# A change to a kernel

A Trainium2 kernel in Tile for eight cores. Each change is traced through the code before it is run; then its result is given, and at the end why.

## The inputs

From the reference program:

~~~python
kernel_name = 'mk_conv_preact_d2_conv_nchw512_53fb84'
~~~

The reference program's inputs, by name, type and shape, before any split over the cores:

~~~text
x: bfloat16 [8, 512, 64, 64]
L0_conv_w_q: bfloat16 [512, 512]
L0_conv_w_off1: bfloat16 [64]
L0_conv_b_off1: bfloat16 [64]
L0_conv_w_off2: bfloat16 [2, 64]
L0_conv_w_kv: bfloat16 [1024, 512]
L0_conv_w_out: bfloat16 [512, 512]
L0_conv_b_out: bfloat16 [512]
L1_conv_conv_w: bfloat16 [32, 512]
L1_conv_conv_b: bfloat16 [32]
L1_conv_dw_w: bfloat16 [32, 1, 3, 3]
L1_conv_dw_b: bfloat16 [32]
L1_conv_fc1_w: bfloat16 [256, 1024]
L1_conv_fc1_b: bfloat16 [256]
L1_conv_fc2_w: bfloat16 [1024, 256]
L1_conv_fc2_b: bfloat16 [1024]
L1_conv_de_w: bfloat16 [32, 1, 3, 3]
L1_conv_de_b: bfloat16 [32]
L1_conv_out_w: bfloat16 [512, 32]
L1_conv_out_b: bfloat16 [512]
~~~

## The kernel

This version passes the check below. Parts that the changes do not touch are left out, as marked.

~~~python
import contextlib
import numpy as np
from concourse import mybir, bass
from concourse.libnrt import (
    PhysicalAddress,
    get_dma_mask_from_physical,
    logical_to_physical_core_id,
)
BF = mybir.dt.bfloat16
F32 = mybir.dt.float32
U32 = mybir.dt.uint32
ACT = mybir.ActivationFunctionType
OP = mybir.AluOpType
AX = mybir.AxisListType
POOL = mybir.EngineType.Pool
NC_ = 8
GROUPS = [list(range(8))]
def input_shard_spec():
    return {}
class Plan:
    caps = {"xc": 5, "S": 2, "P": 4, "Z": 1, "rz": 3, "O": 2, "att": 2, "W": 1, "fo": 4}
    hop = 0.2
    haste = 30.0
    comm = 6.5
    gate = {1: [("On", 2, 3)], 2: [("On", 4, 3), ("out", 0, 0)], 7: [("out", 4, 2)]}
    turn = {"Sp": 1, "Zp": 2, "Op": 2, "H2q": 3}
    def __init__(self, nb, step):
# ... lines 28 to 39 left out
        for n in reversed(self.topo()):
            o = self.ops[n]
            level[n] = o[1] + max(
                [level[c] + (0.0 if c[0] == n[0] else o[4] + self.hop) for c in self.succ[n]], default=o[4]
            )
        self.prio = {n: n[1] * step - level[n] - self.haste * (n[0][0] in "HT") for n in self.ops}
    def topo(self):
        nd = {n: len(o[2]) for n, o in self.ops.items()}
        out = [n for n, k in nd.items() if k == 0]
        for n in out:
            for c in self.succ[n]:
                nd[c] -= 1
                if nd[c] == 0:
                    out.append(c)
        return out
    def add(self, n, engine, length, deps, take=None, post=0.0, until=()):
        self.ops[n] = [engine, length, list(deps), take, post]
        if take:
            self.frees[take, n] = list(until)
    def sample(self, b, nb):
        def o(kind, *a):
            return (kind, b) + a
        add, R4 = self.add, range(4)
        add(o("X"), "SP", 0.6, [], "xc", 3.0, [o("T3e", t) for t in R4])
        for m in R4:
            for jt in range(2):
# ... lines 66 to 104 left out
    def order(self):
# ... lines 106 to 116 left out
        while len(out) < len(self.ops):
            best = None
            for n in ready:
                eng, _, _, take, _ = self.ops[n]
                t = max(engine[eng], earliest[n])
                if eng == "PE" and self.turn.get(n[0], 0) != tiling:
                    t += 0.1
                if take and len(rings[take]) >= self.caps[take]:
                    t0 = freed.get((take, rings[take][-self.caps[take]]))
                    if t0 is None:
                        continue
                    t = max(t, t0)
                if best is None or (t, self.prio[n]) < best[:2]:
                    best = (t, self.prio[n], n)
            t, _, n = best
# ... lines 132 to 139 left out
            for key in owner.get(n, ()):
                last[key] = max(last.get(key, 0.0), end + post + self.hop)
                left[key] -= 1
                if left[key] == 0:
                    freed[key] = last[key]
            for c in self.succ[n]:
                lat = 0.0 if c[0] == n[0] else post + (self.hop if self.ops[c][0] != eng else 0.13)
                earliest[c] = max(earliest[c], end + lat)
                nd[c] -= 1
                if nd[c] == 0:
                    ready.append(c)
        self.end = max(engine.values())
        return out
def kernel(tc, ins, outs):
    nc = tc.nc
    out = outs[0]
    oc_view = out.rearrange("b c h w -> b c (h w)")
    ins = {n: h[:] for n, h in ins.items()}
    x = ins["x"]
    pid = nc.partition_id()
    tabs = [nc.dram_tensor(f"tab{m}", [8192, 64], BF) for m in range(4)]
    ident_np = np.eye(128, dtype=np.float32)
    blk = np.kron(np.eye(8, dtype=np.float32), np.full((16, 16), 1.0 / 16.0, np.float32))
    ident_d = nc.inline_tensor(ident_np)
    blk_d = nc.inline_tensor(blk)
    jj = np.arange(256)
    basep = np.zeros((128, 2, 2), np.float32)
    for jt in range(2):
        for p in range(128):
            j = jt * 128 + p
            basep[p, jt, 0] = (j // 16) * 64.0 / 15.0 - 0.5
            basep[p, jt, 1] = (j % 16) * 64.0 / 15.0 - 0.5
    base_full = np.broadcast_to(basep[:, :, None, None, :], (128, 2, 4, 2, 2)).reshape(128, 32).copy()
    base_d = nc.inline_tensor(base_full)
    goff = np.zeros((128, 2, 4, 2), np.float32)
    goff[:, :, :, 1] = 1.0
    goff_d = nc.inline_tensor(goff.reshape(128, 16).copy())
    msk_np = np.ones((8, 128), np.float32)
    msk_np[7, :] = 0.0
    msk_d = nc.inline_tensor(msk_np)
    with (
        tc.sbuf_pool(name="cst", bufs=1) as cst,
        tc.psum_pool(name="ps", bufs=2) as ps,
        contextlib.ExitStack() as stack,
    ):
        pa = stack.enter_context(tc.sbuf_pool(name="pa", bufs=1))
        wrk = pa
        nc.scalar.preload_act_table_set("natural_log_exp_and_others")
        def psS():
            return ps.tile([128, 1024], F32, name="S", tag="S")
        def psO():
            return ps.tile([128, 512], F32, name="O", tag="O")
        def psZ():
            return ps.tile([128, 512], F32, name="Z", tag="Z", bufs=1)
        def psW():
            return ps.tile([128, 512], F32, name="W", tag="W", bufs=1)
        ident_f = pa.tile([128, 128], F32, name="ident_f")
        nc.scalar.dma_start(out=ident_f[:], in_=ident_d[:])
        blk_f = cst.tile([128, 128], F32, name="blk_f")
        nc.scalar.dma_start(out=blk_f[:], in_=blk_d[:])
        xf = cst.tile([128, 4, 4096], BF, name="xf")
        xs = x[bass.ds(pid, 1)].rearrange("b (k p) h w -> p (b k) (h w)", p=128)
        wq_n = pa.tile([128, 4, 512], BF, name="wq_n")
        for k in range(4):
            for h in range(2):
                nc.sync.dma_start(out=xf[:, k, h * 2048 : h * 2048 + 2048], in_=xs[:, k, h * 2048 : h * 2048 + 2048])
        nc.sync.dma_start(out=wq_n[:], in_=ins["L0_conv_w_q"].rearrange("(t p) c -> p t c", p=128))
        woff1 = pa.tile([128, 1], F32, name="woff1")
        boff1 = pa.tile([128, 1], F32, name="boff1")
        w2b = pa.tile([128, 4], F32, name="w2b")
# ... lines 210 to 219 left out
        base_t = pa.tile([128, 32], F32, name="base_t")
        nc.sync.dma_start(out=base_t[:], in_=base_d[:])
        goff_t = pa.tile([128, 16], F32, name="goff_t")
        nc.sync.dma_start(out=goff_t[:], in_=goff_d[:])
        wkv_n = pa.tile([128, 8, 512], BF, name="wkv_n")
        nc.sync.dma_start(out=wkv_n[:], in_=ins["L0_conv_w_kv"].rearrange("(t p) c -> p t c", p=128))
        wo_n = pa.tile([128, 4, 512], BF, name="wo_n")
        nc.sync.dma_start(out=wo_n[:], in_=ins["L0_conv_w_out"].rearrange("(t p) c -> p t c", p=128))
        convw_n = pa.tile([32, 512], BF, name="convw_n")
        nc.sync.dma_start(out=convw_n[:], in_=ins["L1_conv_conv_w"])
        outw_n = pa.tile([128, 4, 32], BF, name="outw_n")
# ... lines 231 to 233 left out
        f1_n = pa.tile([128, 2, 160], BF, name="f1_n")
# ... lines 235 to 237 left out
        f2a_n = pa.tile([128, 256], BF, name="f2a_n")
        f2b_n = pa.tile([32, 256], BF, name="f2b_n")
        nc.sync.dma_start(out=f2a_n[:], in_=ins["L1_conv_fc2_w"][bass.ds(n0, 128), :])
        nc.sync.dma_start(out=f2b_n[:], in_=ins["L1_conv_fc2_w"][bass.ds(n1, 32), :])
        mask = cst.tile([128, 1], F32, name="mask")
        nc.sync.dma_start(out=mask[:], in_=msk_d[bass.ds(pid, 1), :].rearrange("o p -> p o"))
        f2brow = cst.tile([128, 160], BF, name="f2brow")
# ... lines 245 to 247 left out
        dwb = cst.tile([32, 1], F32, name="dwb")
        nc.gpsimd.dma_start(out=dwb[:], in_=ins["L1_conv_dw_b"].unsqueeze(1))
        dww = pa.tile([128, 9], BF, name="dww")
# ... lines 251 to 254 left out
        dew = pa.tile([128, 9], BF, name="dew")
        outb = cst.tile([128, 4], F32, name="outb")
        bout = cst.tile([128, 4], F32, name="bout")
        f1b = cst.tile([128, 2], F32, name="f1b")
        convb = cst.tile([32, 1], F32, name="convb")
        deb = cst.tile([32, 1], BF, name="deb")
# ... lines 261 to 269 left out
        ident = cst.tile([128, 128], BF, name="ident")
        nc.vector.tensor_copy(ident[:], ident_f[:])
        blk2_f = cst.tile([128, 128], F32, name="blk2_f")
        nc.vector.tensor_scalar(blk2_f[:], blk_f[:], 1.0 / 4096.0, None, op0=OP.mult)
        ones = cst.tile([128, 64], BF, name="ones")
        nc.gpsimd.memset(ones[:], 1.0)
        wkvT = pa.tile([128, 4, 1024], BF, name="wkvT")
        woT = cst.tile([128, 4, 512], BF, name="woT")
        flip = [0]
        def evac(dst, src):
            flip[0] ^= 1
            if flip[0]:
                nc.vector.tensor_copy(dst, src)
            else:
                nc.scalar.copy(dst, src)
        def transpose_weight(dst, src, t0):
            pt = ps.tile([128, 2048], BF, name="TS", tag="S")
            for k in range(4):
                for t in range(4):
                    nc.tensor.transpose(
                        pt[:, k * 512 + t * 128 : k * 512 + t * 128 + 128],
                        src[:, t0 + t, k * 128 : k * 128 + 128],
                        ident[:],
                    )
            for k in (0, 2):
                (nc.scalar.copy if k else nc.vector.tensor_copy)(
                    dst[:, k : k + 2, t0 * 128 : t0 * 128 + 512],
                    pt[:, k * 512 : k * 512 + 1024].rearrange("p (k o) -> p k o", k=2),
                )
# ... lines 299 to 302 left out
        wqp = ps.tile([128, 2048], BF, name="TS", tag="S")
# ... lines 304 to 308 left out
        NB = 5
        st_b = pa.tile([128, 4, NB, 6], F32, name="st_b")
        mv = cst.tile([128, 4, 2], F32, name="mv")
        sa = cst.tile([128, 4], F32, name="sa")
        sq = cst.tile([128, 4], F32, name="sq")
        ND = NB * 512
        for k in range(4):
            for s in range(NB):
                nc.vector.bn_stats(st_b[:, k, s, :], xf[:, k, s * 512 : s * 512 + 512])
            junk = pa.tile([128, 4096 - ND], BF, name="junk", bufs=1)
            nc.scalar.activation(junk[:], xf[:, k, ND:], ACT.Copy, accum_out=sa[:, k : k + 1])
            junk2 = pa.tile([128, 4096 - ND], BF, name="junk2", tag="junk", bufs=1)
            nc.scalar.activation(junk2[:], xf[:, k, ND:], ACT.Square, accum_out=sq[:, k : k + 1])
            nc.vector.bn_aggr(mv[:, k, :], st_b[:, k].rearrange("p s d -> p (s d)"))
        me = cst.tile([128, 2, 4], F32, name="me")
        tmp4 = cst.tile([128, 4], F32, name="tmp4")
# ... lines 325 to 331 left out
        def group_norm(me_ap, ab, eps, wrk):
            pg = psW()
            nc.tensor.matmul(pg[:, 0:8], lhsT=blk_f[:], rhs=me_ap, start=True, stop=True)
            gs = wrk.tile([128, 2, 4], F32, name="gs")
            nc.vector.tensor_copy(gs[:].rearrange("p a b -> p (a b)"), pg[:, 0:8])
            t1 = wrk.tile([128, 4], F32, name="t1")
            nc.vector.tensor_tensor(t1[:], gs[:, 0, :], gs[:, 0, :], op=OP.mult)
            nc.vector.scalar_tensor_tensor(t1[:], gs[:, 1, :], eps, t1[:], op0=OP.add, op1=OP.subtract)
            nc.scalar.activation(t1[:], t1[:], ACT.Ln)
            nc.scalar.activation(ab[:, 0, :], t1[:], ACT.Exp, scale=-0.5)
            nc.vector.scalar_tensor_tensor(ab[:, 1, :], gs[:, 0, :], -1.0, ab[:, 0, :], op0=OP.mult, op1=OP.mult)
            return gs
        ab1 = cst.tile([128, 2, 4], F32, name="ab1")
        cwT = cst.tile([128, 4, 32], BF, name="cwT")
        cb = cst.tile([128, 4], F32, name="cb")
        owp = cst.tile([128, 4, 512], BF, name="owp")
        f1a = cst.tile([128, 256], BF, name="f1a")
        f1e = cst.tile([32, 256], BF, name="f1e")
        f2T = cst.tile([128, 2, 160], BF, name="f2T")
        tap = pa.tile([128, 4], F32, name="tap")
# ... lines 352 to 364 left out
        diag = cst.tile([128, 9, 32], BF, name="diag")
# ... lines 366 to 372 left out
        cws = [cst.tile([128, 4, 64], BF, name=f"cws{i}") for i in range(2)]
        for i in range(2):
            nc.gpsimd.memset(cws[i][:], 0.0)
        ybz = [cst.tile([128, 1], F32, name=f"ybz{i}") for i in range(2)]
        for i in range(2):
            nc.gpsimd.memset(ybz[i][:], 0.0)
        ypad = [cst.tile([128, 10, 66], BF, name=f"ypad{i}") for i in range(2)]
        ystk = [cst.tile([128, 4, 32], BF, name=f"ystk{i}") for i in range(2)]
        for i in range(2):
            nc.gpsimd.memset(ypad[i][:], 0.0)
            nc.gpsimd.memset(ystk[i][:], 0.0)
        def prep_rest():
            pt = ps.tile([128, 512], BF, name="T", tag="W", bufs=1)
            for k in range(4):
                nc.tensor.transpose(pt[:, k * 32 : k * 32 + 32], convw_n[:, k * 128 : k * 128 + 128], ident[0:32, 0:32])
            nc.vector.tensor_copy(cwT[:].rearrange("p a b -> p (a b)"), pt[:, 0:128])
            ow_rep = pa.tile([128, 4, 4, 32], BF, name="ow_rep")
            nc.vector.tensor_copy(ow_rep[:], outw_n[:].unsqueeze(2).broadcast_to([128, 4, 4, 32]))
            pt = ps.tile([128, 512], BF, name="T", tag="W", bufs=1)
            for t in range(4):
                nc.tensor.transpose(pt[:, t * 128 : t * 128 + 128], ow_rep[:, t].rearrange("p s c -> p (s c)"), ident[:])
            ow4 = pa.tile([128, 512], BF, name="ow4")
            nc.vector.tensor_copy(ow4[:], pt[:])
            pb = psW()
            for t in range(4):
                nc.tensor.matmul(
                    pb[:, t : t + 1], lhsT=ow4[0:32, t * 128 : t * 128 + 128], rhs=deb[:], start=True, stop=True
                )
            nc.vector.tensor_tensor(cb[:], pb[:, 0:4], outb[:], op=OP.add)
            for ph in range(4):
                nc.vector.tensor_scalar(owp[:, ph, :], ow4[:], tap[:, ph : ph + 1], None, op0=OP.mult)
            pt = ps.tile([128, 512], BF, name="T", tag="W", bufs=1)
            for t in range(2):
                nc.tensor.transpose(pt[:, t * 128 : t * 128 + 128], f1_n[:, t, 0:128], ident[:])
                nc.tensor.transpose(pt[0:32, 256 + t * 128 : 256 + t * 128 + 128], f1_n[:, t, 128:160], ident[:])
            nc.vector.tensor_copy(f1a[:], pt[:, 0:256])
            nc.vector.tensor_scalar(f1e[:], pt[0:32, 256:512], mask[0:32, :], None, op0=OP.mult)
            pt = ps.tile([128, 512], BF, name="T", tag="W", bufs=1)
            for t in range(2):
                nc.tensor.transpose(pt[:, t * 160 : t * 160 + 128], f2a_n[:, t * 128 : t * 128 + 128], ident[:])
                nc.tensor.transpose(
                    pt[:, t * 160 + 128 : t * 160 + 160], f2b_n[:, t * 128 : t * 128 + 128], ident[0:32, 0:32]
                )
            ptv = pt[:, 0:320].rearrange("p (t n) -> p t n", t=2)
            nc.vector.tensor_copy(f2T[:, :, 0:128], ptv[:, :, 0:128])
            nc.vector.tensor_scalar(f2T[:, :, 128:160], ptv[:, :, 128:160], mask[:], None, op0=OP.mult)
            nc.vector.tensor_scalar(f2brow[:, 128:160], f2brow[:, 128:160], mask[:], None, op0=OP.mult)
        kvT = pa.tile([128, 2, 512], BF, name="kvT")
        kvf = pa.tile([128, 4, 256], BF, name="kvf")
        qall = cst.tile([128, 4, 8, 512], BF, name="qall")
        qcs = [qall[:, m] for m in range(4)]
        qts, gats = {}, {}
        def q_table(m, tbs, first=False):
            if 0 in tbs:
                qts[m] = pa.tile([128, 32, 128], BF, name="qt", bufs=4)
            qt = qts[m]
            tv = tabs[m][:].rearrange("(p t g) c -> p (t g c)", p=128, g=2)
            for tb in tbs:
                pS = psS()
                for t in range(8):
                    tt = tb * 8 + t
                    for k in range(4):
                        nc.tensor.matmul(
                            pS[:, t * 128 : t * 128 + 128],
                            lhsT=xf[:, k, tt::32],
                            rhs=wqs[:, k, m * 128 : m * 128 + 128],
                            start=(k == 0),
                            stop=(k == 3),
                        )
                if first:
                    pbr = psZ()
                    for m in range(4):
                        nc.tensor.matmul(
                            pbr[:, m * 128 : m * 128 + 128],
                            lhsT=bqr[:, m : m + 1].broadcast_to([128, 128]),
                            rhs=ident_f[:],
                            start=True,
                            stop=True,
                        )
                    nc.vector.tensor_copy(brep[:], pbr[:])
                nc.vector.tensor_tensor(
                    qt[:, tb * 8 : tb * 8 + 8, :],
                    pS[:].rearrange("p (t c) -> p t c", t=8),
                    brep[:, m * 128 : m * 128 + 128].unsqueeze(1).broadcast_to([128, 8, 128]),
                    op=OP.add,
                )
                if tb % 2 or tb > 1:
                    lo, hi = (0 if tb == 1 else tb * 1024), tb * 1024 + 1024
                    nc.sync.dma_start(out=tv[:, lo:hi], in_=qt[:].rearrange("p t c -> p (t c)")[:, lo:hi])
        def q_gather(m):
            gat = pa.tile([128, 2, 2, 2, 3, 64], BF, name="gat", bufs=2)
            for jt in range(2):
                for g in range(2):
                    for r in range(2):
                        q = ((jt * 4 + m) * 2 + g) * 2 + r
                        nc.gpsimd.indirect_dma_start(
                            gat[:, jt, g, r].rearrange("p a c -> p (a c)"),
                            None,
                            tabs[m][:],
                            bass.IndirectOffsetOnAxis(ap=idx[:, q : q + 1], axis=0),
                        )
            gats[m] = gat
        def q_sum(m, jts=(0, 1)):
            gat = gats[m]
            for jt in jts:
                q0 = (jt * 4 + m) * 2
                wv = wc[:, q0 : q0 + 2].rearrange("p g r c -> p (g r) c").unsqueeze(3).broadcast_to([128, 4, 2, 64])
                pr = pa.tile([128, 2, 4, 64], BF, name="pr", bufs=2)
                nc.vector.tensor_tensor(
                    pr[:].rearrange("p g (r a) c -> p (g r) a c", a=2),
                    gat[:, jt, :, :, 0:3:2, :].rearrange("p g r a c -> p (g r) a c"),
                    wv,
                    op=OP.mult,
                )
                h2 = pa.tile([128, 2, 2, 64], BF, name="h2", bufs=2)
                nc.vector.tensor_tensor(h2[:], pr[:, :, 0:2, :], pr[:, :, 2:4, :], op=OP.add)
                nc.vector.tensor_tensor(
                    kvT[:, jt, m * 128 : m * 128 + 128].rearrange("p (g c) -> p g c", g=2),
# ... lines 491 to 494 left out
        def q_feats(m):
            pt = ps.tile([128, 512], BF, name="T", tag="W", bufs=1)
            for jt in range(2):
                nc.tensor.transpose(
                    pt[:, jt * 128 : jt * 128 + 128], kvT[:, jt, m * 128 : m * 128 + 128], ident[:]
                )
            nc.vector.tensor_copy(kvf[:, m, :], pt[:, 0:256])
        qss = {}
        def q_turn(m, half):
            if half == 0:
                qss[m] = pa.tile([128, 8, 512], BF, name="qs", bufs=4)
            qv = qss[m][:].rearrange("c r (p t) -> c t (r p)", t=32)
            pt = ps.tile([128, 2048], BF, name="TS", tag="S")
            for tt in range(16):
                nc.tensor.transpose(pt[:, tt * 128 : tt * 128 + 128], qts[m][:, half * 16 + tt, :], ident[:])
            cp = nc.vector.tensor_copy if m == 1 or (m, half) == (3, 0) else nc.scalar.copy
            for tb in range(2 * half, 2 * half + 2):
                cp(
                    qv[:, tb * 8 : tb * 8 + 8, :],
                    pt[:, (tb % 2) * 1024 : (tb % 2) * 1024 + 1024].rearrange("c (t p) -> c t p", t=8),
                )
        def q_send(m, cc):
            cc.remote_dma_broadcast_einops(qcs[m], qss[m][:], remote_sem=cc.sems[m], rearrange="R P S F -> S P R F")
        kv_mine = cst.tile([128, 4, 512], BF, name="kv_mine")
        pkv = {}
        def kv_part(m):
            if m == 0:
                pkv["v"] = psS()
            pv = pkv["v"]
            if m == 2 or m == 3:
                pk = psS()
                ks = (0, 1, 2) if m == 2 else (3,)
            for jt in range(2):
                nc.tensor.matmul(
                    pv[:, jt * 512 : jt * 512 + 512],
                    lhsT=kvf[:, m, jt * 128 : jt * 128 + 128],
                    rhs=wkvT[:, m, 512:1024],
                    start=(m == 0),
                    stop=(m == 3),
                )
            if m == 3:
                nc.scalar.copy(
                    kv_mine[:, :, 256:512].rearrange("p m (t c) -> p t m c", t=2),
                    pv[:].rearrange("p (t m c) -> p t m c", t=2, m=4),
                )
            if m < 2:
                return
            for ot in range(4):
                for k in ks:
                    nc.tensor.matmul(
                        pk[:, ot * 256 : ot * 256 + 256],
                        lhsT=wkvT[:, k, ot * 128 : ot * 128 + 128],
                        rhs=kvf[:, k, :],
                        start=(k == ks[0]),
                        stop=(k == ks[-1]),
                    )
            if m == 2:
                pkv["k"] = pa.tile([128, 1024], F32, name="kpart", tag="tg")
                nc.scalar.mul(pkv["k"][:], pk[:], 0.125)
            else:
                nc.vector.scalar_tensor_tensor(
                    kv_mine[:, :, 0:256],
                    pk[:].rearrange("p (m j) -> p m j", m=4),
                    0.125,
                    pkv["k"][:].rearrange("p (m j) -> p m j", m=4),
                    op0=OP.mult,
                    op1=OP.add,
                )
        wqs = pa.tile([128, 4, 512], BF, name="wqs")
        nm2 = pa.tile([128, 4, 2], BF, name="nm2")
        bqr = pa.tile([128, 4], F32, name="bqr")
        brep = pa.tile([128, 512], F32, name="brep")
        bq = pa.tile([128, 4], F32, name="bq")
        nmf = pa.tile([128, 4], F32, name="nmf")
        xds = xf[:].rearrange("p k (h w) -> p k h w", w=64)
        tg = pa.tile([128, 4, 256], F32, name="tg")
        with tc.manual_schedule():
            gs1 = group_norm(me[:].rearrange("p a b -> p (a b)"), ab1, 1e-5, pa)
            for i in range(5):
                nc.tensor.matmul(warm[:], lhsT=ident[:], rhs=xf[:, 3, i * 512 : i * 512 + 512], start=True, stop=True)
            for k in range(4):
                src = wqp[:, k * 512 : k * 512 + 512]
                if k >= 2:
                    nc.scalar.activation(wqs[:, k, :], src, ACT.Copy, scale=ab1[:, 0, k : k + 1])
                else:
                    nc.vector.tensor_scalar(wqs[:, k, :], src, ab1[:, 0, k : k + 1], None, op0=OP.mult)
            nc.vector.tensor_scalar(nmf[:], gs1[:, 0, :], -1.0, None, op0=OP.mult)
            nc.vector.tensor_copy(nm2[:, :, 0], nmf[:])
            nc.vector.tensor_tensor(nm2[:, :, 1], nmf[:], nm2[:, :, 0], op=OP.subtract)
            pqs = []
            for m2 in range(2):
                pq = psO()
                pqs.append(pq)
                for mm in range(2):
                    m = m2 * 2 + mm
                    for k in range(4):
# ... lines 591 to 596 left out
                        )
            pbq = psW()
            for m in range(4):
                for k in range(4):
# ... lines 601 to 607 left out
            nc.vector.tensor_reduce(
                out=bqr[:], in_=pbq[:, 0:8].rearrange("p (m t) -> p m t", t=2), op=OP.add, axis=AX.X
            )
            nc.vector.tensor_scalar(bq[:], bqr[:], woff1[:], boff1[:], op0=OP.mult, op1=OP.add)
# ... lines 612 to 619 left out
        seen = pa.tile([1, 4, 8], BF, name="seen")
# ... lines 621 to 623 left out
        ):
# ... lines 625 to 632 left out
            off = pa.tile([128, 32], F32, name="off")
            th = nc.scalar.activation(off[:], po[:, 0:32], ACT.Tanh)
            pl = nc.scalar.preload_act_table_set("natural_log_exp_and_others")
            tc.add_manual_dep(
# ... lines 637 to 641 left out
            pp = pa.tile([128, 32], F32, name="pp")
            nc.vector.scalar_tensor_tensor(pp[:], off[:], 4.0 * 64.0 / 15.0, base_t[:], op0=OP.mult, op1=OP.add)
            fl = pa.tile([128, 32], F32, name="fl")
# ... lines 645 to 648 left out
            idf = pa.tile([128, 16, 2], F32, name="idf")
# ... lines 650 to 652 left out
            idx = pa.tile([128, 32], U32, name="idx")
# ... lines 654 to 656 left out
            wt = pa.tile([128, 2, 32], F32, name="wt")
            nc.vector.tensor_tensor(wt[:, 0, :], fl[:], pp[:], op=OP.subtract)
            nc.vector.tensor_scalar(wt[:, 1, :], wt[:, 0, :], 1.0, None, op0=OP.add)
            wneg = pa.tile([128, 2, 32], F32, name="wneg")
            nc.vector.tensor_scalar(wneg[:], wt[:], -1.0, None, op0=OP.mult)
            nc.vector.tensor_tensor(wt[:], wt[:], wneg[:], op=OP.max)
            nc.vector.tensor_scalar(wt[:], wt[:], -1.0, 1.0, op0=OP.mult, op1=OP.add)
            nc.vector.tensor_scalar(wt[:], wt[:], 0.0, None, op0=OP.max)
            wtv = wt[:].rearrange("p n (q d) -> p n q d", d=2)
            wc = pa.tile([128, 16, 2, 2], BF, name="wc")
            for r in range(2):
                for c in range(2):
                    nc.vector.tensor_tensor(wc[:, :, r, c], wtv[:, r, :, 0], wtv[:, c, :, 1], op=OP.mult)
            q_table(1, [0, 1, 2, 3])
            q_gather(1)
# ... lines 672 to 681 left out
            for m in (0, 2):
                for half in range(2):
                    q_turn(m, half)
                    q_turn(m + 1, half)
                q_send(m, cc)
                q_send(m + 1, cc)
                if m == 0:
                    q_sum(2)
            transpose_weight(wkvT, wkv_n, 0)
            transpose_weight(wkvT, wkv_n, 4)
            for m in range(3):
                q_feats(m)
            for m in range(3):
                kv_part(m)
            q_sum(3)
            q_feats(3)
            kv_part(3)
            for m in range(4):
                cc.wait_inc(cc.sems[m], 16, acquire=[qcs[m]])
        xkv = xf[:].rearrange("p m (b n) -> p m b n", n=512)
        with (
            tc.collective(replica_groups=GROUPS, shared_outs=[xf[:]], sems=4) as cc,
            tc.manual_schedule(),
        ):
            for m in range(4):
                if m > 1:
                    nc.gpsimd.tensor_copy(seen[:, m, :], xkv[0:1, m - 2, :, 0])
                cc.remote_dma_broadcast_einops(
                    xkv[:, m], kv_mine[:, m, :], remote_sem=cc.sems[m], repeat="R p f -> S p R f"
                )
                cc.wait_inc(cc.sems[m], 16, acquire=[xkv[:, m]])
            transpose_weight(woT, wo_n, 0)
            prep_rest()
        stack.close()
        wrk = stack.enter_context(tc.sbuf_pool(name="pb", bufs=2, reuse_waits="tile"))
        NST = 7
        stg = [wrk.tile([128, 7, 512], BF, name=f"stg{i}", bufs=1) for i in range(NST)]
        yas = [wrk.tile([128, 8, 64], F32, name=f"ya{i}", bufs=1) for i in range(4)]
        salls = [wrk.tile([128, 8, 8], F32, name=f"sall{i}", bufs=1) for i in range(8)]
        late = [t[:, :, b : b + 2, :] for b in (1, 3, 5) for t in (xkv, qall[:])]
        slots = [[t[:, r - 1, :] for r in range(1, 8)] for t in stg]
        slots += [[t[:, r // 2, r % 2, :] for r in range(1, 8)] for t in late]
        whole = [t[:] for t in stg] + late
        T = {}
        odma, copied, normed = [], {}, {}
        NB = Plan.caps
        def after(later, earlier, why):
            tc.add_manual_dep(
                later.ins,
                earlier.ins.name,
                mybir.DependencyInfo(mybir.DependencyClass.Sync, mybir.DependencyReason.DATA),
                reason=why,
            )
        def X(b):
            T["x", b] = xc = wrk.tile([128, 4, 512], BF, name="xc", bufs=NB["xc"])
            nc.sync.dma_start(
                out=xc[:], in_=x[b].rearrange("(k p) h w -> p k (h w)", p=128)[:, :, bass.ds(pid * 512, 512)]
            )
        def Sp(b, m, jt):
            T["S", b, m, jt] = pS = psS()
            for h in range(2):
                nc.tensor.matmul(
                    pS[:, h * 512 : h * 512 + 512],
                    lhsT=xkv[64 * h : 64 * h + 64, m, b, jt * 128 : jt * 128 + 128],
                    rhs=qcs[m][64 * h : 64 * h + 64, b, :],
                    start=True,
                    stop=True,
                )
        def Se(b, m, jt):
            if jt == 0:
                T["P", b, m] = wrk.tile([128, 2, 2, 512], BF, name="P", bufs=NB["P"])
            P, pS = T["P", b, m], T.pop(("S", b, m, jt))
            nc.scalar.activation(P[:, jt].rearrange("p a b -> p (a b)"), pS[:], ACT.Exp)
        def Zp(b, m):
            T["Z", b, m] = pZ = psZ()
            P = T["P", b, m]
            for jt in range(2):
                for h in range(2):
                    nc.tensor.matmul(
                        pZ[64 * h : 64 * h + 64, :],
                        lhsT=ones[:],
                        rhs=P[:, jt, h, :],
                        start=(jt == 0),
                        stop=(jt == 1),
                    )
        def Zl(b, m):
            pZ = T.pop(("Z", b, m))
            lz = wrk.tile([128, 512], F32, name="lz", bufs=1)
            nc.scalar.activation(lz[:], pZ[:], ACT.Ln)
            T["rz", b, m] = rz = wrk.tile([128, 512], F32, name="rz", bufs=NB["rz"])
            nc.scalar.activation(rz[:], lz[:], ACT.Exp, scale=-1.0)
        def Op(b, m):
            T["O", b, m] = pO = psO()
            P = T["P", b, m]
            for jt in range(2):
                for h in range(2):
                    v0 = 256 + jt * 128 + h * 64
                    nc.tensor.matmul(
                        pO[64 * h : 64 * h + 64, :],
                        lhsT=xkv[:, m, b, v0 : v0 + 64],
                        rhs=P[:, jt, h, :],
                        start=(jt == 0),
                        stop=(jt == 1),
                    )
        def On(b, m):
            if m == 0:
                T["att", b] = wrk.tile([128, 4, 512], BF, name="att", bufs=NB["att"])
            pO, rz = T.pop(("O", b, m)), T.pop(("rz", b, m))
            normed[b, m] = nc.vector.tensor_tensor(T["att", b][:, m, :], pO[:], rz[:], op=OP.mult)
        def Wp(b, ot):
            T["w", b, ot] = pw = psO()
            for m in range(4):
                nc.tensor.matmul(
                    pw[:],
                    lhsT=woT[:, m, ot * 128 : ot * 128 + 128],
                    rhs=T["att", b][:, m, :],
                    start=(m == 0),
                    stop=(m == 3),
                )
        def We(b, ot):
            if ("st", b) not in T:
                T["st", b] = wrk.tile([128, 2, 4], F32, name="st", bufs=8)
            pw, x2 = T.pop(("w", b, ot)), T["x", b]
            nc.vector.scalar_tensor_tensor(
                x2[:, ot, :],
                pw[:],
                bout[:, ot : ot + 1],
                x2[:, ot, :],
                op0=OP.add,
                op1=OP.add,
                accum_out=T["st", b][:, 0, ot : ot + 1],
            )
        def sq(b, ot):
            x2, acc = T["x", b][:, ot, :], T["st", b][:, 1, ot : ot + 1]
            jk = wrk.tile([128, 512], BF, name=f"jk{ot % 2}", bufs=1)
            if ot % 2 == 0:
                nc.scalar.activation(jk[:], x2, ACT.Square, accum_out=acc)
            else:
                nc.vector.scalar_tensor_tensor(jk[:], x2, 1.0, x2, op0=OP.mult, op1=OP.mult, accum_out=acc)
        def Ws(b):
            sall = salls[b]
            cc.remote_dma_broadcast_einops(
                sall[:], T["st", b][:].rearrange("p a b -> p (a b)"), remote_sem=cc.sems[b], repeat="R p f -> S p R f"
            )
            cc.wait_inc(cc.sems[b], 16, acquire=[sall[:]])
        def H1a(b):
            T["me", b] = me2 = wrk.tile([128, 8], F32, name="me2", bufs=4)
            nc.vector.tensor_reduce(out=me2[:], in_=salls[b][:].rearrange("p r f -> p f r"), op=OP.add, axis=AX.X)
        def H1p(b):
            T["pg", b] = pg = psW()
            nc.tensor.matmul(pg[:, 0:8], lhsT=blk2_f[:], rhs=T["me", b][:], start=True, stop=True)
        def H1e(b):
            pg = T["pg", b]
            T["gs", b] = gs = wrk.tile([128, 2, 4], F32, name="gs", bufs=4)
            nc.vector.tensor_copy(gs[:].rearrange("p a b -> p (a b)"), pg[:, 0:8])
            T["t1", b] = t1 = wrk.tile([128, 4], F32, name="t1", bufs=4)
            nc.vector.tensor_tensor(t1[:], gs[:, 0, :], gs[:, 0, :], op=OP.mult)
            nc.vector.scalar_tensor_tensor(t1[:], gs[:, 1, :], 1e-5, t1[:], op0=OP.add, op1=OP.subtract)
        def H1n(b):
            t1 = T["t1", b]
            T["rstd", b] = rstd = wrk.tile([128, 4], F32, name="rstd", bufs=4)
            nc.scalar.activation(t1[:], t1[:], ACT.Ln)
            nc.scalar.activation(rstd[:], t1[:], ACT.Exp, scale=-0.5)
        def H1c(b):
            rstd, gs, cw = T["rstd", b], T["gs", b], cws[b % 2]
            T["nm", b] = nm = wrk.tile([128, 4], BF, name="nm", bufs=4)
            nc.vector.scalar_tensor_tensor(nm[:], gs[:, 0, :], -1.0, rstd[:], op0=OP.mult, op1=OP.mult)
            nc.vector.tensor_tensor(cw[:, :, 0:32], cwT[:], rstd[:].unsqueeze(2).broadcast_to([128, 4, 32]), op=OP.mult)
        def H2p(b):
            pg, nm = T["pg", b], T["nm", b]
            for k in range(4):
                nc.tensor.matmul(
                    pg[0:32, 8:9], lhsT=cwT[:, k, :], rhs=nm[:, k : k + 1], start=(k == 0), stop=(k == 3)
                )
        def H2y(b):
            nc.vector.tensor_tensor(ybz[b % 2][0:32, :], T.pop(("pg", b))[0:32, 8:9], convb[:], op=OP.add)
        def H2q(b):
            T["py", b] = py = psW()
            for k in range(4):
                c0 = 64 * (k % 2)
                nc.tensor.matmul(
                    py[c0 : c0 + 64, :],
                    lhsT=cws[b % 2][:, k, :],
                    rhs=T["x", b][:, k, :],
                    start=(k < 2),
                    stop=(k >= 2),
                )
        def H2e(b):
            py = T.pop(("py", b))
            nc.vector.tensor_scalar(
                ypad[b % 2][:, 1:9, 1:65], py[:].rearrange("p (h w) -> p h w", w=64), ybz[b % 2][:], None, op0=OP.add
            )
# ... lines 874 to 887 left out
        def H3e(b):
            pd = T.pop(("pd", b))
            T["ydc", b] = ydc = wrk.tile([32, 160], BF, name="ydc")
            nc.vector.tensor_scalar(ydc[:, 0:128], pd[0:32, 0:128], dwb[:], None, op0=OP.add)
            nc.vector.tensor_copy(ydc[:, 128:160], pd[0:32, 128:160])
        def H4p(b):
            ydc = T["ydc", b]
            T["pt", b] = pt = ps.tile([128, 512], BF, name="T", tag="W", bufs=1)
            nc.tensor.transpose(pt[:, 0:32], ydc[:, 0:128], ident[0:32, 0:32])
            nc.tensor.transpose(pt[0:32, 32:64], ydc[:, 128:160], ident[0:32, 0:32])
        def H4e(b):
            pt = T.pop(("pt", b))
            T["yd", b] = yd = wrk.tile([128, 2, 32], BF, name="yd")
            nc.vector.tensor_copy(yd[:, 0, :], pt[:, 0:32])
            nc.vector.tensor_copy(yd[0:32, 1, :], pt[0:32, 32:64])
        def H5p(b):
            yd = T["yd", b]
            T["p1", b] = p1 = psW()
            for t in range(2):
                c0 = t * 128
                nc.tensor.matmul(
                    p1[:, t * 32 : t * 32 + 32], lhsT=f1a[:, c0 : c0 + 128], rhs=yd[:, 0, :], start=True, stop=False
                )
                nc.tensor.matmul(
                    p1[:, t * 32 : t * 32 + 32], lhsT=f1e[:, c0 : c0 + 128], rhs=yd[0:32, 1, :], start=False, stop=True
                )
        def H5e(b):
            T["y1", b] = y1 = wrk.tile([128, 64], F32, name="y1", bufs=4)
            nc.vector.tensor_copy(y1[:], T.pop(("p1", b))[:, 0:64])
        def H5s(b):
            ya = yas[b % 4]
            cc.remote_dma_broadcast_einops(ya[:], T["y1", b][:], remote_sem=cc.sems[8 + b], repeat="R p f -> S p R f")
            for d in copied.get((b - 2, 0) if b < 7 else (4, 2), []) + [normed[at] for at in ((2, 3), (4, 3)) if at == (2 * b, 3)]:
                after(cc.last_trigger, d, "slots free")
            cc.wait_inc(cc.sems[8 + b], 16, acquire=[ya[:]])
        def T2a(b):
            ysum = wrk.tile([128, 64], F32, name="ysum")
            nc.vector.tensor_reduce(out=ysum[:], in_=yas[b % 4][:].rearrange("p r f -> p f r"), op=OP.add, axis=AX.X)
            T["yr", b] = yr = wrk.tile([128, 2, 4, 32], BF, name="yr")
            for t in range(2):
                nc.vector.tensor_scalar(
                    yr[:, t],
                    ysum[:, t * 32 : t * 32 + 32].unsqueeze(1).broadcast_to([128, 4, 32]),
                    f1b[:, t : t + 1],
                    None,
                    op0=OP.add,
                )
        def T2p(b):
            yr = T["yr", b]
            T["p2", b] = p2 = psW()
            for t in range(2):
                nc.tensor.matmul(
                    p2[:, 0:160],
                    lhsT=yr[:, t].rearrange("p s c -> p (s c)"),
                    rhs=f2T[:, t, :],
                    start=(t == 0),
                    stop=(t == 1),
                )
        def T2e(b):
            yk = ystk[b % 2]
            p2v = T.pop(("p2", b))[:, 0:160].rearrange("p (h w) -> p h w", w=32)
            fbv = f2brow[:].rearrange("p (h w) -> p h w", w=32)
            for s in range(4):
                dy, dx = s // 2, s % 2
                sl = slice(32 * s, 32 * s + 32)
                nc.vector.tensor_tensor(
                    yk[sl, :, 0 : 32 - dx], p2v[sl, dy : dy + 4, dx:32], fbv[sl, dy : dy + 4, dx:32], op=OP.add
                )
        def T3p(b, ot):
            T["pf", b, ot] = pf = psO()
            pfv = pf[:].rearrange("p (a u b v) -> p u v a b", a=4, u=2, b=32, v=2)
            for ph in range(4):
                nc.tensor.matmul(
                    pfv[:, ph // 2, ph % 2],
                    lhsT=owp[:, ph, ot * 128 : ot * 128 + 128],
                    rhs=ystk[b % 2][:],
                    start=True,
                    stop=True,
                )
        def T3e(b, ot):
            T["fo", b, ot] = fo = wrk.tile([128, 512], BF, name="fo", bufs=NB["fo"])
            nc.vector.scalar_tensor_tensor(
                fo[:], T.pop(("pf", b, ot))[:], cb[:, ot : ot + 1], T["x", b][:, ot, :], op0=OP.add, op1=OP.add
            )
        def T3s(b, ot):
            fo = T.pop(("fo", b, ot))
            piece = 4 * b + ot
            q = piece % 11 if piece < 28 else (11, 12, 6, 7)[piece - 28]
            sem = cc.sems[16 + piece]
            for arm in tc.SwitchCoreId([POOL], n=256):
# ... lines 978 to 984 left out
                if me_ == 0:
                    cc.wait_inc(sem, sum(bin(v).count("1") for v in masks[1:]), acquire=[whole[q]])
                else:
                    cc.remote_dma(
# ... lines 989 to 1014 left out
        work = dict(
            X=X, Sp=Sp, Se=Se, Zp=Zp, Zl=Zl, Op=Op, On=On, Wp=Wp, We=We, sq=sq, Ws=Ws, H1a=H1a, H1p=H1p, H1e=H1e,
# ... lines 1017 to 1019 left out
        bufs = [t[:] for t in salls + yas + stg] + late
# ... lines 1021 to 1028 left out
~~~

## The check

Each version is built for the chip and then run in the instruction-level simulator with its race detector on. The run must end, and the outputs must be finite and agree with the reference within bounds. A version can fail by a data race, a semaphore race, a deadlock, NaN or inf, wrong values, a read of memory that it has not written, or a refusal by the build. The simulator fills memory that was never written with NaN and refuses most reads of bytes that still belong to an earlier tile. Tile gives a tile its slot at its first write; tiles of one tag take their slots in the order in which the code first writes them, while other ready work may be reordered; a deadlock over slots is found when the kernel is built. The race detector takes semaphore waits and drains, with what follows from them, as order. Queue order serves between TensorE's matmuls and transposes, except in the row-tile case below; on another engine it does not order a compute instruction's write after an earlier compute instruction's read, whatever the distance. It also counts as data races, when nothing orders them, two engines on one PSUM bank and 32-partition quadrant, reads included; two matmuls from different row tiles of one tiling mode into one bank and quadrant; and two Pool instructions in which different Q7 cores both read or both write the same 16 partitions, the cores being counted from each operand's start partition. A wait on an engine's compute instruction covers its earlier compute instructions. Most reads of SBUF or PSUM bytes last written under another tensor's name are refused, padding included.

## Change 1, to the kernel above

~~~diff
--- before.py
+++ after.py
@@ -13,7 +13,7 @@
 OP = mybir.AluOpType
 AX = mybir.AxisListType
 POOL = mybir.EngineType.Pool
-NC_ = 8
+LIMIT = 60.0
 GROUPS = [list(range(8))]
 def input_shard_spec():
     return {}
@@ -158,6 +158,7 @@
     x = ins["x"]
     pid = nc.partition_id()
     tabs = [nc.dram_tensor(f"tab{m}", [8192, 64], BF) for m in range(4)]
+    xres = nc.dram_tensor("xres", [8, 128, 2048], BF)
     ident_np = np.eye(128, dtype=np.float32)
     blk = np.kron(np.eye(8, dtype=np.float32), np.full((16, 16), 1.0 / 16.0, np.float32))
     ident_d = nc.inline_tensor(ident_np)
@@ -422,6 +423,7 @@
         qall = cst.tile([128, 4, 8, 512], BF, name="qall")
         qcs = [qall[:, m] for m in range(4)]
         qts, gats = {}, {}
+        rsq = pa.tile([128, 4, 4], F32, name="rsq")
         def q_table(m, tbs, first=False):
             if 0 in tbs:
                 qts[m] = pa.tile([128, 32, 128], BF, name="qt", bufs=4)
@@ -441,10 +443,10 @@
                         )
                 if first:
                     pbr = psZ()
-                    for m in range(4):
+                    for mb in range(4):
                         nc.tensor.matmul(
-                            pbr[:, m * 128 : m * 128 + 128],
-                            lhsT=bqr[:, m : m + 1].broadcast_to([128, 128]),
+                            pbr[:, mb * 128 : mb * 128 + 128],
+                            lhsT=bqr[:, mb : mb + 1].broadcast_to([128, 128]),
                             rhs=ident_f[:],
                             start=True,
                             stop=True,
@@ -455,6 +457,13 @@
                     pS[:].rearrange("p (t c) -> p t c", t=8),
                     brep[:, m * 128 : m * 128 + 128].unsqueeze(1).broadcast_to([128, 8, 128]),
                     op=OP.add,
+                )
+                sqj = pa.tile([128, 1024], BF, name="sqj", tag="junk", bufs=1)
+                nc.scalar.activation(
+                    sqj[:],
+                    qt[:, tb * 8 : tb * 8 + 8, :].rearrange("p t c -> p (t c)"),
+                    ACT.Square,
+                    accum_out=rsq[:, m, tb : tb + 1],
                 )
                 if tb % 2 or tb > 1:
                     lo, hi = (0 if tb == 1 else tb * 1024), tb * 1024 + 1024
@@ -524,19 +533,15 @@
             if m == 2 or m == 3:
                 pk = psS()
                 ks = (0, 1, 2) if m == 2 else (3,)
-            for jt in range(2):
-                nc.tensor.matmul(
-                    pv[:, jt * 512 : jt * 512 + 512],
-                    lhsT=kvf[:, m, jt * 128 : jt * 128 + 128],
-                    rhs=wkvT[:, m, 512:1024],
-                    start=(m == 0),
-                    stop=(m == 3),
-                )
-            if m == 3:
-                nc.scalar.copy(
-                    kv_mine[:, :, 256:512].rearrange("p m (t c) -> p t m c", t=2),
-                    pv[:].rearrange("p (t m c) -> p t m c", t=2, m=4),
-                )
+            if m < 3:
+                for jt in range(2):
+                    nc.tensor.matmul(
+                        pv[:, jt * 512 : jt * 512 + 512],
+                        lhsT=kvf[:, m, jt * 128 : jt * 128 + 128],
+                        rhs=wkvT[:, m, 512:1024],
+                        start=(m == 0),
+                        stop=(m == 3),
+                    )
             if m < 2:
                 return
             for ot in range(4):
@@ -559,6 +564,19 @@
                     pkv["k"][:].rearrange("p (m j) -> p m j", m=4),
                     op0=OP.mult,
                     op1=OP.add,
+                )
+            if m == 3:
+                for jt in range(2):
+                    nc.tensor.matmul(
+                        pv[:, jt * 512 : jt * 512 + 512],
+                        lhsT=kvf[:, m, jt * 128 : jt * 128 + 128],
+                        rhs=wkvT[:, m, 512:1024],
+                        start=(m == 0),
+                        stop=(m == 3),
+                    )
+                nc.scalar.copy(
+                    kv_mine[:, :, 256:512].rearrange("p m (t c) -> p t m c", t=2),
+                    pv[:].rearrange("p (t m c) -> p t m c", t=2, m=4),
                 )
         wqs = pa.tile([128, 4, 512], BF, name="wqs")
         nm2 = pa.tile([128, 4, 2], BF, name="nm2")
@@ -698,11 +716,42 @@
             kv_part(3)
             for m in range(4):
                 cc.wait_inc(cc.sems[m], 16, acquire=[qcs[m]])
+        kmax = pa.tile([128, 4], F32, name="kmax")
+        rmax = pa.tile([128, 4], F32, name="rmax")
+        bnd = cst.tile([128, 1], F32, name="bnd")
+        bnds = cst.tile([128, 8], F32, name="bnds")
+        big = cst.tile([128, 1], F32, name="big")
+        flag = cst.tile([128, 1], F32, name="flag")
+        zb = cst.tile([128, 1], F32, name="zb")
+        bad = cst.tile([128, 1], mybir.dt.int32, name="bad")
+        onesf = cst.tile([128, 128], F32, name="onesf")
+        nc.gpsimd.memset(onesf[:], 1.0)
+        def bound():
+            ksq = pa.tile([128, 1024], BF, name="ksq", tag="junk", bufs=1)
+            nc.vector.tensor_reduce(out=rmax[:], in_=rsq[:], op=OP.max, axis=AX.X)
+            nc.scalar.activation(
+                ksq[:].rearrange("p (m j) -> p m j", m=4), kv_mine[:, :, 0:256], ACT.Square, scale=1.0
+            )
+            pk = psS()
+            for h in range(2):
+                for g in range(2):
+                    c0 = h * 512
+                    nc.tensor.matmul(
+                        pk[64 * g : 64 * g + 64, c0 : c0 + 512],
+                        lhsT=ones[:],
+                        rhs=ksq[:, c0 : c0 + 512],
+                        start=True,
+                        stop=True,
+                    )
+            nc.vector.tensor_reduce(out=kmax[:], in_=pk[:].rearrange("p (m j) -> p m j", m=4), op=OP.max, axis=AX.X)
+            nc.vector.tensor_tensor(rmax[:], rmax[:], kmax[:], op=OP.mult)
+            nc.vector.tensor_reduce(out=bnd[:], in_=rmax[:], op=OP.max, axis=AX.X)
         xkv = xf[:].rearrange("p m (b n) -> p m b n", n=512)
         with (
-            tc.collective(replica_groups=GROUPS, shared_outs=[xf[:]], sems=4) as cc,
+            tc.collective(replica_groups=GROUPS, shared_outs=[xf[:], bnds[:]], sems=5) as cc,
             tc.manual_schedule(),
         ):
+            bound()
             for m in range(4):
                 if m > 1:
                     nc.gpsimd.tensor_copy(seen[:, m, :], xkv[0:1, m - 2, :, 0])
@@ -710,9 +759,82 @@
                     xkv[:, m], kv_mine[:, m, :], remote_sem=cc.sems[m], repeat="R p f -> S p R f"
                 )
                 cc.wait_inc(cc.sems[m], 16, acquire=[xkv[:, m]])
+                if m == 0:
+                    cc.remote_dma_broadcast_einops(
+                        bnds[:].unsqueeze(2), bnd[:], remote_sem=cc.sems[4], repeat="R p f -> S p R f"
+                    )
+                    cc.wait_inc(cc.sems[4], 16, acquire=[bnds[:]])
             transpose_weight(woT, wo_n, 0)
             prep_rest()
+            nc.vector.tensor_reduce(out=big[:], in_=bnds[:], op=OP.max, axis=AX.X)
+            nc.vector.tensor_scalar(big[:], big[:], LIMIT * LIMIT, None, op0=OP.is_le)
+            pu = psW()
+            nc.tensor.matmul(pu[:, 0:1], lhsT=onesf[:], rhs=big[:], start=True, stop=True)
+            nc.vector.tensor_scalar(flag[:], pu[:, 0:1], 127.5, None, op0=OP.is_ge)
+            nc.vector.tensor_scalar(zb[:], flag[:], 200.0, -200.0, op0=OP.mult, op1=OP.add)
+            nc.vector.tensor_scalar(bad[:], flag[:], -1.0, 1.0, op0=OP.mult, op1=OP.add)
+        unsafe = nc.values_load(bad[0:1, 0:1], min_val=0, max_val=1)
         stack.close()
+        def exact(b, pool):
+            att = pool.tile([128, 4, 512], BF, name="attx", bufs=2)
+            for m in range(4):
+                for it in range(4):
+                    po = psO()
+                    for h in range(2):
+                        hs = slice(64 * h, 64 * h + 64)
+                        pS = psS()
+                        nc.tensor.matmul(
+                            pS[:, 0:256],
+                            lhsT=qcs[m][hs, b, it * 128 : it * 128 + 128],
+                            rhs=xkv[hs, m, b, 0:256],
+                            start=True,
+                            stop=True,
+                        )
+                        top = pool.tile([128, 1], F32, name="top", bufs=2)
+                        nc.vector.tensor_reduce(out=top[:], in_=pS[:, 0:256], op=OP.max, axis=AX.X)
+                        nc.vector.tensor_scalar(top[:], top[:], -1.0, None, op0=OP.mult)
+                        pr = pool.tile([128, 256], BF, name="prx", bufs=2)
+                        zs = pool.tile([128, 1], F32, name="zs", bufs=2)
+                        nc.scalar.activation(pr[:], pS[:, 0:256], ACT.Exp, bias=top[:], accum_out=zs[:])
+                        nc.vector.reciprocal(zs[:], zs[:])
+                        nc.vector.tensor_scalar(pr[:], pr[:], zs[:], None, op0=OP.mult)
+                        pt = ps.tile([128, 512], BF, name="T", tag="W", bufs=1)
+                        for jt in range(2):
+                            nc.tensor.transpose(
+                                pt[:, jt * 128 : jt * 128 + 128], pr[:, jt * 128 : jt * 128 + 128], ident[:]
+                            )
+                        prt = pool.tile([128, 256], BF, name="prt", bufs=2)
+                        nc.vector.tensor_copy(prt[:], pt[:, 0:256])
+                        for jt in range(2):
+                            v0 = 256 + jt * 128 + h * 64
+                            nc.tensor.matmul(
+                                po[hs, 0:128],
+                                lhsT=xkv[:, m, b, v0 : v0 + 64],
+                                rhs=prt[:, jt * 128 : jt * 128 + 128],
+                                start=(jt == 0),
+                                stop=(jt == 1),
+                            )
+                    nc.vector.tensor_copy(att[:, m, it * 128 : it * 128 + 128], po[:, 0:128])
+            xb = pool.tile([128, 4, 512], BF, name="xb", bufs=2)
+            nc.sync.dma_start(
+                out=xb[:], in_=x[b].rearrange("(k p) h w -> p k (h w)", p=128)[:, :, bass.ds(pid * 512, 512)]
+            )
+            for ot in range(4):
+                pw = psO()
+                for m in range(4):
+                    nc.tensor.matmul(
+                        pw[:],
+                        lhsT=woT[:, m, ot * 128 : ot * 128 + 128],
+                        rhs=att[:, m, :],
+                        start=(m == 0),
+                        stop=(m == 3),
+                    )
+                nc.vector.tensor_tensor(xb[:, ot, :], xb[:, ot, :], pw[:], op=OP.add)
+            nc.sync.dma_start(out=xres[b], in_=xb[:].rearrange("p k n -> p (k n)"))
+        with tc.sbuf_pool(name="px", bufs=1) as px:
+            with tc.If(unsafe != 0):
+                for b in range(8):
+                    exact(b, px)
         wrk = stack.enter_context(tc.sbuf_pool(name="pb", bufs=2, reuse_waits="tile"))
         NST = 7
         stg = [wrk.tile([128, 7, 512], BF, name=f"stg{i}", bufs=1) for i in range(NST)]
@@ -735,7 +857,12 @@
         def X(b):
             T["x", b] = xc = wrk.tile([128, 4, 512], BF, name="xc", bufs=NB["xc"])
             nc.sync.dma_start(
-                out=xc[:], in_=x[b].rearrange("(k p) h w -> p k (h w)", p=128)[:, :, bass.ds(pid * 512, 512)]
+                out=xc[:],
+                in_=x[b].rearrange("(k p) h w -> p k (h w)", p=128)[:, :, bass.ds(pid * 512, 512)],
+                cond=(unsafe == 0),
+            )
+            nc.sync.dma_start(
+                out=xc[:].rearrange("p k n -> p (k n)"), in_=xres[b], cond=(unsafe != 0)
             )
         def Sp(b, m, jt):
             T["S", b, m, jt] = pS = psS()
@@ -751,7 +878,7 @@
             if jt == 0:
                 T["P", b, m] = wrk.tile([128, 2, 2, 512], BF, name="P", bufs=NB["P"])
             P, pS = T["P", b, m], T.pop(("S", b, m, jt))
-            nc.scalar.activation(P[:, jt].rearrange("p a b -> p (a b)"), pS[:], ACT.Exp)
+            nc.scalar.activation(P[:, jt].rearrange("p a b -> p (a b)"), pS[:], ACT.Exp, scale=flag[:])
         def Zp(b, m):
             T["Z", b, m] = pZ = psZ()
             P = T["P", b, m]
@@ -769,7 +896,7 @@
             lz = wrk.tile([128, 512], F32, name="lz", bufs=1)
             nc.scalar.activation(lz[:], pZ[:], ACT.Ln)
             T["rz", b, m] = rz = wrk.tile([128, 512], F32, name="rz", bufs=NB["rz"])
-            nc.scalar.activation(rz[:], lz[:], ACT.Exp, scale=-1.0)
+            nc.scalar.activation(rz[:], lz[:], ACT.Exp, bias=zb[:], scale=-1.0)
         def Op(b, m):
             T["O", b, m] = pO = psO()
             P = T["P", b, m]
~~~

### Trace

1. Inventory, in diff order.
- `NC_` gives way to `LIMIT = 60.0`.
- New DRAM `xres` [8,128,2048] BF; `rsq` [128,4,4] F32 in `pa`.
- `q_table`: inner loop variable becomes `mb`; a ScalarE Square into `sqj` (tag `junk`, bufs=1) fills `rsq[:, m, tb]`.
- `kv_part`: for m=3 the `pv` matmuls and copy move behind the `pk` work (tag S).
- `bound()`: `ksq` (tag `junk`), a `psS` tile, `kmax`, `rmax`, `bnd`.
- Second collective: `bnds` shared, sems 4 to 5, one more broadcast, then `big`, `pu` (tag W), `flag`, `zb`, `bad`.
- `values_load`, `exact` under `tc.If`, pool `px`.
- `X`: two conditional DMAs. `Se`: `scale=flag[:]`. `Zl`: `bias=zb[:]`.

2. `NC_` appears in no other printed line; the groups use `range(8)` directly. T3s is partly left out, so a use there cannot be checked.

3. The rename: before it, the inner loop left m at 3, so the following `brep[:, m * 128 ...]` read the slice of 3. With `mb`, the slice is that of the argument, and `rsq[:, m, tb]` gets the same m. The call with `first=True` is left out, but the new form takes the right slice for any m.

4. `sqj`: the `junk` slot holds 4096-2560 = 1536 bf16, and 1024 fit. Its input is `qt[:, tb*8:tb*8+8, :]`, flattened to 1024, written by the VectorE add just before. Can bufs=1 form a cycle? Each `sqj` is both written and released by a ScalarE instruction that waits on VectorE's add and on the slot's earlier holder, also ScalarE's, and that add waits on PE. The earlier `junk` tiles have no reader besides their own writers. No edge leads back. For m=1, tb 0, 1, 2 and 3 fill four distinct fp32 columns. The calls for m=0, 2, 3 are left out; sixteen columns need all of them, which the full `qt` transposes in `q_turn` also need.

5. `kv_part`: m=0 takes `pv` (two banks), with start on each jt half in its own bank. m=1 and m=2 accumulate. m=2 takes `pk` in the other S slot, released by `nc.scalar.mul`. m=3 takes `pk` there again, eight matmul groups or fewer (four ot, one k), evacuated by VectorE, then the `pv` matmuls with stop. Could the `pk` starts clear `pv`'s bits? As the Trainium skill's PSUM page states, a start clears only the bank it writes, and `pv` is in other banks. Two slots suffice, since nothing between asks for a third S tile: `q_feats` uses W. The final copy writes columns 256:512 of `kv_mine`, disjoint from the 0:256 write.

6. `bound()` operands: `rsq` reduces over its last axis to [128,4]. `ksq` is 4*256 = 1024 columns, squared from `kv_mine[:, :, 0:256]`, which `kv_part(3)` wrote. `ones` is [128,64] BF, so each matmul writes 64 partitions at 64g and 512 columns, exactly one bank. The four matmuls cover both halves in both banks, so the reduction of `pk` reads no unwritten word. K is 128 in all, so there are no differing row tiles. The products stay nonnegative, and finite unless a square or product overflows. The sum covers both heads and eight positions, so it only overestimates a logit squared.

7. Does the exchange disturb the semaphores? `sems=5` gives index 4, used by nothing else in this context. `bnds[:].unsqueeze(2)` is [128,8,1] and the source [128,1] matches "R p f -> S p R f" with f=1. The wait is for 16, as for the other broadcasts of this form. `bnds` is in `shared_outs` and has no earlier writer or reader. `bnd` is written by VectorE before the send, an edge Tile records. In flight there may now be kv 0, the bound, and kv 1 before the `seen` copy at m=2 throttles. The added send carries 4 bytes per partition and destination. The Trainium skill does not say how many remote sends the ring holds, which leaves some risk.

8. The decision: `big` = 1 where the per-partition maximum is at most 3600. `onesf.T @ big` is a count up to 128 on every partition; 127.5 separates all from not all. `flag` is 1 or 0, `zb` is 0 or -200, `bad` is 0 or 1. `onesf` is a full fp32 memset, written before use. `pu` column 0 is written for all 128 partitions, and that column alone is read. Every core holds the same eight bounds only if all arrived, which the wait of 16 covers.

9. Branch safe (flag 1): `Se` is exp(1*S), `Zl` is exp(-lz+0), the same values as before. A [128,1] fp32 SBUF pointer for scale or bias is legal on ScalarE. The first DMA in `X` fills `xc`; the second is skipped, so `xres`, unwritten here, is not read.

10. Branch unsafe (flag 0): P = exp(0) = 1, Z = 256, rz = exp(-5.5-200), which is zero in fp32. `att` is 0, `Wp` gives 0, and x2 = bout + `xres`. `exact` must then deliver x + attention·W. Run b=0, m=0, it=0: `pS` is queries by keys [128,256]; `top` is minus the row maximum; the row sum is at least 1, so the reciprocal is finite. The transposed `pr` gives keys by queries; `po[hs, 0:128]` takes lhsT [128,64], moving [128,128]. After h=0 and h=1 all 128 partitions are written and copied. At it=3 `att` columns 384:512 are filled; at m=3 the tile is complete. The residual and the write to `xres[b]` have shape [128,2048]. `bout` is not added twice, because `exact` omits it.

11. Row tiles in `exact`: h=0 uses rows 0-63, h=1 rows 64-127. Do they share a bank? Each h allocates a new S tile of two banks, and a slot is taken again only after the ScalarE Exp has read it, which follows the matmul's completion. `po` groups contract over 128 rows. The transposes are bf16 with even runs. Tags S, O and W have 2, 2 and 1 slots; `pt` is copied before the next transpose asks, so no wait loops back.

12. Space: `px` holds two `attx` and two `xb` of 4 KiB, about 17 KiB with the small tiles, opened after `pa` closes and closed before `pb` opens. The lasting growth in `cst` is 512 B plus a few small tiles; no sum of the pools is made here.

13. DMA order in `X`: both write `xc` from SP. The Trainium skill's DMA page says one queue does not order two DMAs' writes. Both destinations are the same tile, so Tile places a semaphore wait between them. The `xres` write inside the If and the read outside are tracked as `tabs` writes and gathers are. Whether a skipped DMA still completes its semaphore rests on `cond`, which no line shows.

14. Weighing: no printed line yields a certain fault. The riskiest new access is the conditional pair into `xc`; complementary conditions on one register, plus the tile's write-after-write edge, close it. Residual risks are the builder's handling of `cond` and `If`, and the additional send in flight. The forecast is that the version passes, with outputs unchanged on the safe branch.

Verdict before the run: it passes the check (chance of passing: 66 in 100).

### Result

The version passed the check.

## Why change 1 passed

A near version read memory that it had not written, or went out of bounds:

~~~text
concourse.bass_interp.WorkerFailure: Worker process crashed during simulation: 1 (exit code 1), 2 (exit code 1), 3 (exit code 1), 4 (exit code 1), 5 (exit code 1), 6 (exit code 1), 7 (exit code 1), 8 (exit code 1)
Worker 1 raised RuntimeError: Attempt to read data for sbuf tensor rsq_332 (id: 71) accessed memory that's partially uninitialized
(The other workers' errors are in this exception's `raised`, and on stderr.)
~~~

From that version to this one:

~~~diff
--- before.py
+++ after.py
@@ -444,8 +444,8 @@
                 if first:
                     pbr = psZ()
-                    for m in range(4):
+                    for mb in range(4):
                         nc.tensor.matmul(
-                            pbr[:, m * 128 : m * 128 + 128],
-                            lhsT=bqr[:, m : m + 1].broadcast_to([128, 128]),
+                            pbr[:, mb * 128 : mb * 128 + 128],
+                            lhsT=bqr[:, mb : mb + 1].broadcast_to([128, 128]),
                             rhs=ident_f[:],
                             start=True,
~~~

The fragile place is `rsq`. `nc.vector.tensor_reduce(out=rmax[:], in_=rsq[:], ...)` in `bound()` reads all 4 × 4 columns, and each has one writer, `accum_out=rsq[:, m, tb : tb + 1]` in `q_table`. That writer follows the `if first:` block and uses the Python name `m`.

In the near version the bias loop there was `for m in range(4)`, so it left `m` at 3. The Square of that pass wrote row 3 instead of the argument's row, and the argument's column stayed unwritten. The message names `rsq_332` as "partially uninitialized". The reduce is likely the read, being the only printed one. The call with `first=True` is not printed; the message implies that its argument was not 3.

With `mb`, every pass writes its own column. The deciding rules are Python's loop scoping, from the code, and the check's refusal of unwritten memory, from the message.

The old loop also stands in the kernel before change 1. There no write indexed by the name `m` came after it in `q_table`. If the unprinted call with `first=True` covers a single `tb`, the old loop could only pick the wrong `brep` slice; with several, the later passes would also take the `wqs` columns of 3. The check let the kernel through. The rename corrects that as well.

On a chip. No chip run of this version is shown, and a pass in the simulator leaves that open.

The trace in hindsight. The forecast was right. Step 3 decided it: the inner loop "left m at 3", and `mb` gives `rsq` and `brep` the argument's row. Step 4 counted the sixteen columns but never joined the two into an unwritten read, and step 14 ranked the `cond` pair as the riskiest access instead.

Step 5 is loose in "eight matmul groups or fewer": there are exactly four. Step 12 is false in "about 17 KiB": `attx` and `xb` take 16 KiB, `prx` and `prt` 1 KiB each, so a little over 18 KiB.

Steps 2 and 4 leaned on left-out lines; step 13 guessed at `cond` and at tracking of `xres`. The pass settles that the builder accepts `cond`, the `If` and the extra send. That the fallback arm was executed is not shown.

To carry over. When a write indexed by a function's argument is added after an inner loop, check that the loop does not rebind that name, and count that every column a later reduction reads gets its own writer.
